# A change to a kernel

A Trainium2 kernel in raw Bass. Each change is traced through the code before it is run; then its result is given, and at the end why.

## The inputs

From the reference program:

~~~python
kernel_name = 'mk_flamingo_gated_d2_seqx_r4_99f862'
~~~

The reference program's inputs, by name, type and shape:

~~~text
x: float32 [4, 512, 512]
ctx_2048: float32 [4, 512, 512]
g_xattn: float32 [2]
g_ffn: float32 [2]
L0_ffn_w_gate: float32 [512, 8]
L0_ffn_wi_0: float32 [8, 512, 256]
L0_ffn_wi_1: float32 [8, 512, 256]
L0_ffn_wo: float32 [8, 256, 512]
L1_xattn_decay: float32 []
L1_xattn_W_in: float32 [512, 512]
L1_xattn_b_in: float32 [512]
L1_xattn_W_out: float32 [512, 512]
L1_xattn_b_out: float32 [512]
L1_xattn_gamma: float32 [512]
L1_xattn_beta: float32 [512]
L1_ffn_Wr: float32 [512, 64]
L1_ffn_router_bias: float32 [64]
L1_ffn_Wg: float32 [64, 512, 128]
L1_ffn_Wu: float32 [64, 512, 128]
L1_ffn_Wd: float32 [64, 128, 512]
L1_ffn_Sg: float32 [2, 512, 512]
L1_ffn_Su: float32 [2, 512, 512]
L1_ffn_Sd: float32 [2, 512, 512]
~~~

## The kernel

This version passes the check below. Parts that the changes do not touch are left out, as marked.

~~~python
from contextlib import ExitStack
import concourse.bass as bass
from concourse import mybir
F32 = mybir.dt.float32
F32R = mybir.dt.float32r
BF16 = mybir.dt.bfloat16
I32 = mybir.dt.int32
U32 = mybir.dt.uint32
ALU = mybir.AluOpType
ACT = mybir.ActivationFunctionType
AX = mybir.AxisListType
P = 128
B, SEQ, D = 4, 512, 512
TILES = B * SEQ // P
TPB = SEQ // P
DB = D // P
HEAD = 64
E0, M0 = 8, 256
E1, H1, TOP1, CAP1 = 64, 128, 4, 128
NSH, HSH = 2, 512
# ... lines 21 to 26 left out
W_RING = 12
# ... lines 28 to 33 left out
def need(eng, sem, value, alone=0):
    if not isinstance(value, int):
        if alone:
            eng.wait_ge(sem, alone)
        eng.wait_ge(sem, value)
    elif value > 0:
        eng.wait_ge(sem, value)
# ... lines 41 to 44 left out
def valid(*tiles, n=TILES):
    return all(not isinstance(k, int) or 0 <= k < n for k in tiles)
def steps(eng, step, n, ring, lead, tail):
    first, last = max(-(-lead // ring), -(-4 // ring)), (n - lead) // ring
# ... lines 49 to 55 left out
def build(nc, A, out):
    ctx = ExitStack()
    with ctx:
        def sb(name, shape, dt=F32, c=ctx, side=None):
            return c.enter_context(nc.sbuf_tensor(name, shape, dt, side=side))
        bank = [ctx.enter_context(nc.psum_tensor(f"bank{n}", [P, 512], F32)) for n in range(8)]
# ... lines 62 to 65 left out
        before = sb("before", [P, P], BF16)
        iota_e = sb("iota_e", [P, E1])
        base0 = sb("base0", [P, E0])
        base1 = sb("base1", [P, E1])
        rowid = sb("rowid", [P, 1])
        gates = sb("gates", [P, 4])
# ... lines 72 to 78 stand in the diff
        power1 = sb("power", [P, TPB])
        tokens1 = sb("tokens", [P, TILES], I32)
        chosen1 = sb("chosen1", [P, E1], BF16)
        tab0 = nc.dram_tensor("tab0", (TAB0_ROWS, D), F32, kind="Internal").ap()
        ytab0 = nc.dram_tensor("ytab0", (L0_TILES * P, D), F32, kind="Internal").ap()
        tab1 = nc.dram_tensor("tab1", (E1 * CAP1, XW), F32, kind="Internal").ap()
        sums1 = nc.dram_tensor("sums1", (B * SEQ, D), F32, kind="Internal").ap()
        out_rows = out.rearrange("b t d -> (b t) d")
        out_begun = ctx.enter_context(nc.semaphore("out_begun"))
        arena0 = ExitStack()
        later = ExitStack()
        with arena0:
# ... lines 91 to 99 left out
            held = ExitStack()
# ... lines 101 to 110 left out
            staged = ExitStack()
# ... lines 112 to 115 left out
        with later:
            with staged:
# ... lines 118 to 120 left out
                T["s_w1"] = [staged.enter_context(nc.semaphore(f"m1_loaded_{n}")) for n in range(W_RING)]
                T["w_sd"] = sb("w_sd", [P, NSH, DB, HSH], F32, later, "right")
                T["flat_hi"], T["flat_lo"] = (sb(n, [P, DB, SEQ], F32R, later, "right") for n in ("flat_hi", "flat_lo"))
                splits = ExitStack()
                T["w_hi"], T["w_lo"] = (sb(n, [P, NSH, 2, DB * HSH], F32R, splits, "right") for n in ("w_hi", "w_lo"))
                def ring():
                    splits.close()
                    T["w1"] = sb("m1_w", [P, W_RING - 3, 3, D], F32, later, "right")
# ... lines 129 to 131 left out
def attention(nc, A, T):
    c = ExitStack()
    with c:
        def sb(name, shape, dt=F32):
            return c.enter_context(nc.sbuf_tensor(name, shape, dt))
        def sem(name):
            return c.enter_context(nc.semaphore(name))
        x_sb, bank = T["x_sb"], T["bank"]
        ident, identb, onesb, before = T["ident"], T["identb"], T["onesb"], T["before"]
# ... lines 141 to 185 left out
        slots = usum[:, 2 * TILES:4 * TILES]
        iota_i = iota_e[0:1, 0:L0_TILES]
        bin_col, woutT = T["bin_col"], T["summary"]
        parts = ExitStack()
        k_hi, k_lo, q_parts = (parts.enter_context(nc.sbuf_tensor(n, [P, 2, 2, D], F32R)) for n in ("k_hi", "k_lo", "q_parts"))
        parts.close()
# ... lines 192 to 237 left out
        def _(sp):
# ... lines 239 to 257 left out
            def behind(u):
# ... lines 259 to 263 left out
                for n in range(2):
                    chunk = t1[u * 2 + n] if isinstance(u, int) else \
                        t1[bass.ds(u * 2 + n, 1)].rearrange("o p r d -> p (o r) d")
                    sp.dma_start(chunk, zeros[:].unsqueeze(1).broadcast_to(
                        [P, E1 * CAP1 // (ZERO_CHUNKS * P), XW])).then_inc(s_zero1, 16)
# ... lines 269 to 296 left out
        def _(pool):
# ... lines 298 to 329 left out
            for i in range(-3, TILES + 3):
# ... lines 331 to 341 left out
                if valid(i + 2):
                    s = i % 2
                    need(pool, q_split, i + 2)
                    nc.gpsimd.tensor_scalar(q[:], x_sb[:, i + 2, :], ln1[:, s, 0:1], ln1[:, s, 1:2],
                                            ALU.mult, ALU.add).then_inc(q_ready, 1)
# ... lines 347 to 357 left out
                cols = [n for n, k in enumerate((i - 1, i + 3)) if valid(k)]
# ... lines 359 to 492 left out
        def _(act):
# ... lines 494 to 496 left out
            def step(i, u, odd):
                s, o = odd, 1 - odd
                for b in range(4):
# ... lines 500 to 506 left out
                    if b == 0 and valid(i - 1):
# ... lines 508 to 510 left out
                        nc.scalar.copy(attn[HEAD:P, :], pO[o * 2 + 1][0:HEAD, :]).then_inc(sums_ready, 1)
# ... lines 512 to 516 left out
                    if b == 0 and valid(i - 2):
                        need(act, xnT_full, i - 1)
                        nc.scalar.copy(xnT[:].rearrange("p d t -> p (d t)"), pT[:]).then_inc(xnT_ready, 1)
# ... lines 520 to 539 left out
            nc.scalar.copy(urow[:], pM[0:B, :]).then_inc(urow_ready, 1)
# ... lines 541 to 543 left out
        def _(dve):
            dve.wait_ge(consts_ready, 1)
            def state_weights():
# ... lines 547 to 551 left out
                nc.vector.tensor_tensor_scan(crow, kdec[:].broadcast_to([1, SEQ]), invt[:].broadcast_to([1, SEQ]),
                                             0.0, ALU.mult, ALU.add).then_inc(crow_ready, 1)
# ... lines 554 to 596 left out
            def step(i, u, odd):
# ... lines 598 to 600 left out
                cols = [n for n, k in enumerate((i - 1, i + 3)) if valid(k)]
# ... lines 602 to 695 left out
def mixture0(nc, A, T):
    c = ExitStack()
    with c:
        def sb(name, shape, dt=F32):
            return c.enter_context(nc.sbuf_tensor(name, shape, dt))
        def sem(name):
            return c.enter_context(nc.semaphore(name))
        bank, ident, tinfo, w01, wo0 = T["bank"], T["ident"], T["tinfo"], T["w01"], T["wo0"]
# ... lines 704 to 708 left out
        x_hi, x_lo = (sb(f"m0_xT_{n}", [P, 2, DB, P], F32R) for n in ("hi", "lo"))
        up_hi, up_lo = (sb(f"m0_up_{n}", [P, DB, 2 * M0], F32R) for n in ("hi", "lo"))
        dn_hi, dn_lo = (sb(f"m0_down_{n}", [P, MB, D], F32R) for n in ("hi", "lo"))
        act_g = sb("m0_silu", [P, M0])
        inter = sb("m0_inter", [P, 2, M0])
        in_hi, in_lo = (sb(f"m0_interT_{n}", [P, 2, MB, P], F32R) for n in ("hi", "lo"))
# ... lines 715 to 719 left out
        dn_hi_ready, dn_lo_ready = sem("down_hi_ready"), sem("down_lo_ready")
        half_used, h_full, g_ready = sem("up_half_used"), sem("h_full"), sem("g_ready")
        in_ready, inT_full, inT_ready = sem("in_ready"), sem("inT_full"), sem("inT_ready")
        dn_used, y_full, y_ready = sem("down_block_used"), sem("y_full"), sem("y_ready")
        pX, pH, pI, pY = bank[0:2], bank[2:4], bank[4:6], bank[6:8]
# ... lines 725 to 760 left out
        def _(pool):
# ... lines 762 to 765 left out
            def step(i, u, q):
                e = expert(pool, tinfo, i)
                for m in range(MB):
                    need(pool, dn_hi_ready, i * MB + (m + 1))
                    nc.gpsimd.tensor_tensor(dn_lo[:, m, :], row(wo0, e * MB + m), dn_hi[:, m, :],
                                            ALU.subtract).then_inc(dn_lo_ready, 1)
            steps(pool, step, N, RING, 0, 0)
        @block.tensor
        def _(pe):
            def step(i, u, q):
# ... lines 776 to 783 left out
                def up(half):
                    need(pe, up_lo_ready, 2 * i + (half + 1))
                    for d in range(half * HALF, half * HALF + HALF):
                        for part, (x, w) in enumerate(((x_hi, up_hi), (x_lo, up_hi), (x_hi, up_lo))):
                            last = nc.tensor.matmul(pH[s][:], x[:, s, d, :], w[:, d, :], start=(d == 0 and part == 0),
                                                    stop=(d == DB - 1 and part == 2))
# ... lines 790 to 802 left out
                if valid(i - 1, n=N):
                    need(pe, inT_ready, i)
                    need(pe, y_ready, i - 2)
                    for m in range(MB):
                        need(pe, dn_lo_ready, (i - 1) * MB + (m + 1))
                        for part, (h, w) in enumerate(((in_hi, dn_hi), (in_lo, dn_hi), (in_hi, dn_lo))):
                            last = nc.tensor.matmul(pY[o][:], h[:, o, m, :], w[:, m, :], start=(m == 0 and part == 0),
                                                    stop=(m == MB - 1 and part == 2))
                        last.then_inc(y_full if m == MB - 1 else dn_used, 1)
                if isinstance(i, int) and i == -1:
                    pe.wait_ge(mrow_ready, 1)
                    for n in range(DB):
                        last = nc.tensor.transpose(pY[1][:, n * B:n * B + B], mrow[:, n * P:n * P + P], ident[0:B, 0:B])
                    last.then_inc(mrow_full, 1)
            pe.wait_ge(T["s_win"], 16)
            for n in range(DB):
                last = nc.tensor.matmul(pY[0][0:B, :], ucol[:, n, :], winT[:, n, :], start=(n == 0), stop=(n == DB - 1))
# ... lines 820 to 822 left out
        def _(act):
            act.wait_ge(T["s_w0"], 16 * 3 * E0)
            def first_half(i):
                need(act, half_used, i)
                e = expert(act, tinfo, i)
                nc.scalar.copy(up_hi[:, 0:HALF, :], blocks(w01, e * DB, HALF)).then_inc(up_hi_ready, 1)
                return e
            def second_half(e):
                nc.scalar.copy(up_hi[:, HALF:DB, :], blocks(w01, e * DB + HALF, HALF)).then_inc(up_hi_ready, 1)
            second_half(first_half(0))
            nc.scalar.activation(act_g[0:1, 0:1], ident[0:1, 0:1], ACT.Silu)
            def step(i, u, q):
                s, o = q % 2, 1 - q % 2
                if valid(i + 1, n=N):
                    need(act, xT_full, i + 2)
                    need(act, h_full, i)
                    nc.scalar.copy(x_hi[:, o].rearrange("p d t -> p (d t)"), pX[o][:]).then_inc(x_hi_ready, 1)
                    e = first_half(i + 1) if valid(i, n=N) else None
                if valid(i, n=N):
                    need(act, h_full, i + 1)
                    need(act, in_ready, i)
                    nc.scalar.activation(act_g[:], pH[s][:, 0:M0], ACT.Silu).then_inc(g_ready, 1)
                if valid(i + 1, n=N) and valid(i, n=N):
                    second_half(e)
                if valid(i, n=N):
                    e = expert(act, tinfo, i)
                    for m in range(MB):
                        need(act, y_full if m == MB - 1 else dn_used, i)
                        nc.scalar.copy(dn_hi[:, m, :], row(wo0, e * MB + m)).then_inc(dn_hi_ready, 1)
                if valid(i - 1, n=N):
                    need(act, y_full, i)
                    need(act, stored[o], (u * (RING // 2) + (q - 1) // 2) * 16)
                    nc.scalar.copy(y[:, o, :], pY[o][:]).then_inc(y_ready, 1)
            steps(act, step, N, RING, 1, 1)
        @block.vector
        def _(dve):
            def split_up(i, e, half):
                at = slice(half * HALF, half * HALF + HALF)
                need(dve, up_hi_ready, 2 * i + (half + 1))
                nc.vector.tensor_tensor(up_lo[:, at, :], blocks(w01, e * DB + half * HALF, HALF), up_hi[:, at, :],
                                        ALU.subtract).then_inc(up_lo_ready, 1)
            def step(i, u, q):
                s, o = q % 2, 1 - q % 2
                if valid(i - 1, n=N):
                    need(dve, inT_full, i)
                    need(dve, y_full, i - 2)
                    hi = in_hi[:, o].rearrange("p m t -> p (m t)")
                    nc.vector.tensor_copy(hi, pI[o][:, 0:M0])
                    dve.drain()
                    nc.vector.tensor_tensor(in_lo[:, o].rearrange("p m t -> p (m t)"), pI[o][:, 0:M0], hi,
                                            ALU.subtract).then_inc(inT_ready, 1)
                if valid(i + 1, n=N):
                    need(dve, x_hi_ready, i + 2)
                    nc.vector.tensor_tensor(x_lo[:, o].rearrange("p d t -> p (d t)"), pX[o][:],
                                            x_hi[:, o].rearrange("p d t -> p (d t)"), ALU.subtract).then_inc(x_lo_ready, 1)
                if isinstance(i, int) and i == -1:
                    dve.wait_ge(mrow_full, 2)
                    nc.vector.tensor_tensor(mstate[:], pY[1][:, 0:DB * B].rearrange("p (n b) -> p n b", b=B),
# ... lines 881 to 884 left out
                if valid(i, n=N):
                    need(dve, g_ready, i + 1)
                    need(dve, inT_full, i - 1)
                    nc.vector.tensor_tensor(inter[:, s, :], act_g[:], pH[s][:, M0:2 * M0],
                                            ALU.mult).then_inc(in_ready, 1)
# ... lines 890 to 895 left out
            nc.vector.tensor_copy(mrow, pY[0][0:B, :]).then_inc(mrow_ready, 1)
# ... lines 897 to 900 left out
def middle(nc, A, T):
    c = ExitStack()
    with c:
        def sb(name, shape, dt=F32):
            return c.enter_context(nc.sbuf_tensor(name, shape, dt))
        def sem(name):
            return c.enter_context(nc.semaphore(name))
        x_sb, bank, ident, onesb, before = T["x_sb"], T["bank"], T["ident"], T["onesb"], T["before"]
        gates, iota_e, summary = T["gates"], T["iota_e"], T["summary"]
        flat_hi, flat_lo, w_hi, w_lo = T["flat_hi"], T["flat_lo"], T["w_hi"], T["w_lo"]
# ... lines 911 to 913 left out
        pY = pG + pU
# ... lines 915 to 918 left out
        flatTt = z.rearrange("p j (d t) -> p j d t", d=DB)
        wr = sb("wr", [P, DB, E1])
        bias_r = sb("bias_r", [P, E1])
# ... lines 922 to 930 left out
        logits = sb("logits1", [P, TPB, E1])
# ... lines 932 to 934 left out
        onehot = sb("onehot1", [P, TPB, TOP1, E1], BF16)
        pair = sb("pair1", [P, TPB, 2, E1], BF16)
        mask = sb("mask1", [P, TPB, E1], BF16)
        chosen = T["chosen1"]
        junk = sb("junk1", [P, TPB * TOP1, E1])
        posf = sb("posf", [P, TPB * TOP1])
        woutT, mstate = summary, T["mstate"]
# ... lines 942 to 957 left out
        gathered = [sem(f"y0_gathered_{j}") for j in range(TPB)]
        beta_ready, wexp_ready = sem("beta_ready"), sem("wexp_ready")
        x2_ready, y_ready, xb_ready = (sem(n) for n in ("x2_ready", "ysum_ready", "x_beta_ready"))
# ... lines 961 to 966 stand in the diff
        less_max, exp_ready = sem("less_max"), sem("weights_exp_ready")
        wt1, wsum = sb("wt1", [P, TPB, TOP1]), sb("wsum", [P, TPB])
        tokens = T["tokens1"]
# ... lines 970 to 974 left out
        def turned(j):
            return pX[j % 2]
        def chunk(g, n, half=0):
            return half * SharedExperts.CHUNKS + n if g == 0 else (g + 1) * SharedExperts.CHUNKS + n
# ... lines 979 to 986 left out
        def logits_of(j):
            return pL[:, j * E1:j * E1 + E1]
        def places_of(j):
            return pC[:, j * E1:j * E1 + E1]
        def by_tile(t):
            return t[:].rearrange("p (j k) -> p j k", j=TPB)
        def split_weights(ops, eng, n):
            w, s = SPLITS[n]
            eng.wait_ge(hi_ready, n + 1)
            return ops.tensor_tensor(w_lo[:, NSH - 1 - s, w, :], stage[w][:, s, :], w_hi[:, s, w, :], ALU.subtract)
# ... lines 997 to 1009 left out
        def _(pool):
# ... lines 1011 to 1014 left out
            def gather(n, tiles):
                for j in tiles:
# ... lines 1017 to 1024 left out
            def dispatch(g, tiles):
                pool.wait_ge(slot_ready, g + 1)
                for j in tiles:
                    for k in range(TOP1):
                        nc.gpsimd.indirect_dma_start(
                            T["tab1"], bass.IndirectOffsetOnAxis(slot1[:, j, k:k + 1], 0), flat[:, j, :], None,
                            bounds_check=E1 * CAP1 - 1, oob_is_err=False).then_inc(scattered, 16)
# ... lines 1032 to 1038 left out
            def keep_low(n):
                for j in range(TPB):
                    pool.wait_ge(fT_ready, TPB * n + j + 1)
                    cols = slice(j * P, j * P + P)
                    nc.gpsimd.tensor_tensor(flat_lo[:, :, cols], flatTt[:, j], flat_hi[:, :, cols],
                                            ALU.subtract).then_inc(fT_kept, 1)
# ... lines 1045 to 1070 left out
        def _(pe):
# ... lines 1072 to 1094 left out
            def transposed(g, j):
                need(pe, flat_ready, g * TPB + (j + 1))
                if g == 0 and j == 0:
                    pe.wait_ge(summary_ready, B)
                if j >= 2:
                    need(pe, fT_ready, g * TPB + (j - 1))
                for d in range(DB):
                    last = nc.tensor.transpose(turned(j)[:, d * P:d * P + P], flat[:, j, d * P:d * P + P], ident[:])
                last.then_inc(fT_full, 1)
            def logit(g, j):
                need(pe, fT_ready, g * TPB + (j + 1))
                if j == 0:
                    need(pe, mask_ready, g)
                for d in range(DB):
                    last = nc.tensor.matmul(logits_of(j), flatTt[:, j, d, :], wr[:, d, :],
# ... lines 1110 to 1136 left out
            def step(g):
                for half, cols in halves(g):
                    for n in range(SharedExperts.CHUNKS):
                        if with_shared(g):
                            if n == 0:
                                need(pe, fT_kept, g * TPB + (half + 1) * 2 if g == 0 else g * TPB + TPB)
                            gate, up = gate_up(g, n)
                            split = (lo_ready, NSH + 1 + n // (HSH // P)) if g == 0 and half == 0 and n in (0, 4) else None
                            shared.up(pe, chunk(g, n, half), n, gate, up, cols, fresh=(half == 0 and n < 2), split=split)
# ... lines 1146 to 1160 left out
                for j in range(TPB):
                    if g == 0 and j == 0:
                        pe.wait_ge(sd_loaded, 16 * NSH)
                    if with_down(g):
                        shared.down(pe, g, j, pY, chunk(g, SharedExperts.CHUNKS - 1, 1) + 1)
# ... lines 1166 to 1174 left out
        def _(act):
# ... lines 1176 to 1179 left out
            def first_part(which):
                for w, s in which:
                    nc.scalar.copy(w_hi[:, s, w, :], stage[w][:, s, :]).then_inc(hi_ready, 1)
# ... lines 1183 to 1189 left out
            def summary_rows(bs):
                for b in bs:
                    act.wait_ge(rows_full, b + 1)
                    nc.scalar.copy(summary[:, b, :], row_bank[b][:]).then_inc(summary_ready, 1)
            def flat_tile(g, j):
                nc.scalar.activation(flat[:, j, 0:D], x_sb[:, g * TPB + j, :], ACT.Identity,
                                     scale=lnf[:, j, 0:1], bias=lnf[:, j, 1:2]).then_inc(flat_ready, 1)
            def turn(g, j):
# ... lines 1198 to 1203 stand in the diff
            diagonals(0)
            diagonals(1)
            first_part(SPLITS[1:2])
# ... lines 1207 to 1209 left out
            act.wait_ge(gate_loaded, 16 * NSH)
            first_part(SPLITS[NSH:NSH + 1])
            summary_rows(range(2, B))
# ... lines 1213 to 1220 stand in the diff
                    for n in range(SharedExperts.CHUNKS):
                        if with_shared(g):
                            shared.gate(act, chunk(g, n, half), n, gate_up(g, n)[0], cols)
                        if g == 0 and half == 1 and n == 1:
                            exp_weights(0)
                        if g == 0 and half == 0 and n == 4:
                            for j in range(2, TPB):
                                act.wait_ge(lnf_ready, j + 1)
                                flat_tile(0, j)
                        if g == 0 and half == 0 and n == 5:
                            for j in range(2, TPB):
                                turn(0, j)
                        if prepared(g) and half == len(halves(g)) - 1 and n == SharedExperts.CHUNKS - 1:
                            act.wait_ge(lnf_ready, (g + 2) * TPB)
                            for j in range(TPB):
                                flat_tile(g + 1, j)
                if prepared(g):
                    for j in range(TPB):
                        turn(g + 1, j)
# ... lines 1240 to 1243 left out
        def _(dve):
            nc.vector.tensor_tensor(wtmp[:, 0, :], top0[:, :, 1], top0[:, :, 0], ALU.subtract).then_inc(wexp_ready, 1)
            def split(n):
# ... lines 1247 to 1252 left out
            nc.vector.tensor_scalar(wmix[:, :, 0], wtmp[:, 0, :], gates[:, 2:3], None, ALU.mult)
            dve.drain()
            nc.vector.tensor_tensor(wmix[:, :, 1], wmix[:, :, 0], wtmp[:, 1, :], ALU.mult).then_inc(wexp_ready, 1)
# ... lines 1256 to 1258 left out
            def scale_beta():
                dve.wait_ge(affine_loaded, 32)
                nc.vector.tensor_scalar(beta[:], beta[:], gates[:, 1:2], None, ALU.mult).then_inc(beta_ready, 1)
            def choose(g):
                need(dve, lg_full, g * TPB + TPB)
                nc.vector.tensor_tensor(logits[:], pL[:, 0:TPB * E1].rearrange("p (j e) -> p j e", j=TPB),
                                        bias_r[:].unsqueeze(1).broadcast_to([P, TPB, E1]), ALU.add)
# ... lines 1266 to 1271 left out
                nc.vector.tensor_tensor(wt1[:], m8[:, :, 0:TOP1], m8[:, :, 0:1].broadcast_to([P, TPB, TOP1]),
                                        ALU.subtract).then_inc(less_max, 1)
                dve.drain()
            def mark(g):
                nc.vector.tensor_copy(idxf[:], i8[:, :, 0:TOP1])
                dve.drain()
                shape = [P, TPB * TOP1, E1]
# ... lines 1279 to 1284 left out
            def find(g):
                need(dve, pos_full, g + 1)
                nc.vector.tensor_tensor(junk[:].rearrange("p (j k) e -> p j k e", j=TPB), onehot[:],
                                        pC[:, 0:TPB * E1].rearrange("p (j e) -> p j e", j=TPB).unsqueeze(2).broadcast_to(
                                            [P, TPB, TOP1, E1]), ALU.mult).then_inc(pos_read, 1)
# ... lines 1290 to 1292 left out
            def place(g):
                nc.vector.tensor_scalar(drop[:], posf[:], float(CAP1), float(E1 * CAP1), ALU.is_ge, ALU.mult)
                nc.vector.scalar_tensor_tensor(by_tile(slotf), idxf[:], float(CAP1), by_tile(posf), ALU.mult, ALU.add)
# ... lines 1296 to 1302 left out
                nc.vector.tensor_scalar(wsum[:], wsum[:], gates[:, 3:4], None, ALU.mult)
                dve.drain()
                nc.vector.tensor_tensor(flat[:, :, D + 1 + TOP1:D + 1 + 2 * TOP1], wt1[:],
                                        wsum[:].unsqueeze(2).broadcast_to([P, TPB, TOP1]), ALU.mult)
# ... lines 1307 to 1310 left out
            def scale_and_bias(ln, ready):
                nc.vector.tensor_copy(ln[:, :, 0], rstd[:])
                nc.vector.scalar_tensor_tensor(ln[:, :, 1], mv[:, :, 0], -1.0, rstd[:], ALU.mult,
                                               ALU.mult).then_inc(ready, TPB)
            def measure(tiles=tuple(range(TPB))):
                dve.drain()
                for j in tiles:
                    nc.vector.bn_aggr(mv[:, j, :], bn[:, j, :])
                dve.drain()
                a, z_ = tiles[0], tiles[-1] + 1
# ... lines 1321 to 1323 left out
            def statistics(k, tiles=tuple(range(TPB))):
                measure(tiles)
                rooted(k)
            def combine(g, j):
                t = (g + 1) * TPB + j
                dve.wait_ge(gathered[j], (g + 2) * 32)
                for k in range(2):
                    last = nc.vector.scalar_tensor_tensor(row(x_sb, t), y0[:, j, k, :], row(wmix, t)[:, k:k + 1],
                                                          row(x_sb, t), ALU.mult, ALU.add)
# ... lines 1333 to 1336 left out
            def attend(g):
                rooted(stat(g, 1))
                nc.vector.tensor_scalar(rstd[:], rstd[:], gates[:, 1:2], None, ALU.mult)
                for j in range(TPB):
                    nc.vector.scalar_tensor_tensor(z[:, j, :], z[:, j, :], mv[:, j, 0:1], gamma[:],
                                                   ALU.subtract, ALU.mult)
            def attended(g):
                dve.drain()
                for j in range(TPB):
                    t = (g + 1) * TPB + j
                    dve.wait_ge(xb_ready, t - TPB + 1)
# ... lines 1348 to 1357 stand in the diff
                    dve.wait_ge(gathered[0], 16 * 2)
                for j in tiles:
                    if a == 0:
                        split(j)
                    dve.wait_ge(x2_full, j + 1)
                    nc.vector.bn_stats(bn[:, j, :], x2_bank[j][:])
                measure(tiles)
# ... lines 1365 to 1367 left out
                for j in tiles:
                    dve.wait_ge(summary_ready, 1)
                    nc.vector.scalar_tensor_tensor(z[:, j, :], x2_bank[j][:], rstd[:, j:j + 1], summary[:, 0, :],
                                                   ALU.mult, ALU.add).then_inc(y_made, 1)
                dve.drain()
                for j in tiles:
                    nc.vector.bn_stats(bn[:, j, :], z[:, j, :])
            def attend_to(a):
                tiles = (a, a + 1)
                statistics(first_stat(a, 1), tiles)
                nc.vector.tensor_scalar(rstd[:, a:a + 2], rstd[:, a:a + 2], gates[:, 1:2], None, ALU.mult)
                for j in tiles:
                    nc.vector.scalar_tensor_tensor(z[:, j, :], z[:, j, :], mv[:, j, 0:1], gamma[:],
                                                   ALU.subtract, ALU.mult)
            def take_in(a):
                tiles = (a, a + 1)
                dve.drain()
                for j in tiles:
                    dve.wait_ge(x2b_full, j + 1)
                    nc.vector.scalar_tensor_tensor(x_sb[:, j, :], z[:, j, :], rstd[:, j:j + 1], x2_bank[j][:],
                                                   ALU.mult, ALU.add).then_inc(x3_ready, 1)
                if a:
                    product(0, 2)
                dve.drain()
                for j in tiles:
                    nc.vector.bn_stats(bn[:, j, :], x_sb[:, j, :])
                measure(tiles)
                if a:
                    product(0, 3)
                rooted(first_stat(a, 2))
                nc.vector.tensor_copy(lnf[:, a:a + 2, 0], rstd[:, a:a + 2])
                nc.vector.scalar_tensor_tensor(lnf[:, a:a + 2, 1], mv[:, a:a + 2, 0], -1.0, rstd[:, a:a + 2],
                                               ALU.mult, ALU.mult).then_inc(lnf_ready, 2)
            def product(g, n, half=0):
                shared.product(dve, chunk(g, n, half), n, gate_up(g, n)[1], halves(g)[half][1])
            def made(g):
# ... lines 1404 to 1406 left out
                else:
                    dve.wait_ge(fT_kept, TPB * (g + 1))
                for j in range(TPB):
                    t = (g + 1) * TPB + j
                    nc.vector.scalar_tensor_tensor(z[:, j, :], row(x_sb, t), rstd[:, j:j + 1], summary[:, g + 1, :],
                                                   ALU.mult, ALU.add).then_inc(y_ready, 1)
# ... lines 1413 to 1427 left out
            def first_step():
# ... lines 1429 to 1431 left out
                split(2)
# ... lines 1433 to 1435 left out
                product(0, 0)
                attend_to(2)
                product(0, 1)
                split(3)
                take_in(2)
                combine(0, 0)
                product(0, 4)
                combine(0, 1)
                product(0, 5)
# ... lines 1445 to 1447 left out
                product(0, 6)
                combine(0, 3)
                product(0, 7)
# ... lines 1451 to 1454 left out
                product(0, 0, 1)
                mark(0)
                product(0, 1, 1)
                made(0)
                product(0, 2, 1)
                summed(0)
                product(0, 3, 1)
# ... lines 1462 to 1473 stand in the diff
                choose(1)
                mark(1)
            def step(g):
                for n in range(SharedExperts.CHUNKS):
                    if with_shared(g):
                        product(g, n)
# ... lines 1480 to 1505 left out
                for j in range(TPB):
                    if with_down(g):
                        shared.add(dve, g, j, g * TPB + j, pY)
# ... lines 1509 to 1516 left out
        def _(sp):
# ... lines 1518 to 1530 left out
            def store(g, ready, value):
                tiles = slice(g * TPB, g * TPB + TPB)
                sp.wait_ge(ready, value)
                sp.dma_start(T["out_rows"].rearrange("(t p) d -> p t d", p=P)[:, tiles, :],
                             x_sb[:, tiles, :]).then_inc(T["out_begun"], 16)
# ... lines 1536 to 1542 left out
            sp.wait_ge(fT_kept, TILES)
# ... lines 1544 to 1551 left out
            sp.wait_ge(shared.up_full, chunk(B - 1, SharedExperts.CHUNKS - 1) + 1)
# ... lines 1553 to 1563 left out
def load_rows(sp, T, e):
    sp.dma_start(row_slot(T, e % X_RING), T["tab1"][e * CAP1:(e + 1) * CAP1, :]).then_inc(T["s_w1"][e % W_RING], 16)
def load_expert(sp, A, T, n, e):
    slot = expert_slot(T, n)
    for k, name in enumerate(("L1_ffn_Wg", "L1_ffn_Wu", "L1_ffn_Wd")):
# ... lines 1569 to 1573 left out
def experts(nc, A, T):
    c = ExitStack()
    with c:
        def sb(name, shape, dt=F32):
            return c.enter_context(nc.sbuf_tensor(name, shape, dt))
        def sem(name):
            return c.enter_context(nc.semaphore(name))
        bank, ident = T["bank"], T["ident"]
        x_sb, hidden, w_sd = T["x_sb"], T["hidden"], T["w_sd"]
        RING = 8
        loaded = T["s_w1"]
        slots = [expert_slot(T, n) for n in range(W_RING)]
        up_w = [[t[:, k, :].rearrange("p (b h) -> p b h", b=DB) for k in range(2)] for t in slots]
# ... lines 1587 to 1589 left out
        META = 2 * RING
        token = sb("m1_token", [P, META], I32)
        weight = sb("m1_weight", [P, META])
        match = sb("m1_match", [P, TOP1])
# ... lines 1594 to 1608 stand in the diff
        rest_loaded, rest_ready, stored = sem("rest_loaded"), sem("rest_ready"), sem("out_stored")
        block = c.enter_context(nc.Block())
        def back_at(i):
            return divmod(i - BACK, CHUNKS) if 0 <= i - BACK < TPB * CHUNKS else None
        @block.sync
        def _(sp):
            for e in range(X_EARLY, X_RING - 1):
                load_rows(sp, T, e)
            for e in range(W_EARLY, W_RING - 1):
                load_expert(sp, A, T, e, e)
            for i in range(E1 + 1):
                e = i + X_RING - 1
                if e < E1:
                    need(sp, xT_full, i)
                    need(sp, y_ready, max(i - 1, min(i, 1)))
                    load_rows(sp, T, e)
                e = i + W_RING - 1
                if e < E1:
# ... lines 1627 to 1632 stand in the diff
            pool.wait_ge(T["out_begun"], 16 * B)
            for e in range(E1):
                if e >= SUMS:
                    pool.wait_ge(added[e % SUMS], 16 * (e // SUMS))
# ... lines 1637 to 1640 left out
            for s in range(SUMS):
                pool.wait_ge(added[s], 16 * E1 // SUMS)
            whole, part = (t.rearrange("(n p r) d -> n p (r d)", n=PARTS, p=P) for t in (T["out_rows"], T["sums1"]))
            for n in range(PARTS - 1):
                nc.gpsimd.dma_start(whole[n], part[n], max_dma_last_dim=2 * 4 * D, accum_op=ALU.add).then_inc(stored, 16)
# ... lines 1646 to 1650 left out
        def _(pe):
            for i in range(-1, E1 + 1):
                s, o = i % 2, 1 - i % 2
                if i + 1 < E1:
                    e = i + 1
                    pe.wait_ge(loaded[e % W_RING], 64 * (e // W_RING + 1))
# ... lines 1657 to 1661 left out
                if valid(i, n=E1):
                    pe.wait_ge(xT_ready, i + 1)
                    need(pe, h_ready, i - 1)
                    for k, w in enumerate(up_w[i % W_RING]):
                        for b in range(DB):
                            last = nc.tensor.matmul(pH[s][:, k * CAP1:(k + 1) * CAP1], w[:, b, :], xT[:, s, b, :],
                                                    start=(b == 0), stop=(b == DB - 1))
                    last.then_inc(h_full, 1)
                    if back_at(i):
# ... lines 1671 to 1673 left out
                        last = nc.tensor.matmul(pB[j % 2][:], hidden[:, n, j * P:j * P + P],
                                                w_sd[:, n // (HSH // P), n % (HSH // P), :],
                                                start=(n == 0), stop=(n == CHUNKS - 1))
                        if n == CHUNKS - 1:
                            last.then_inc(back_full, 1)
# ... lines 1679 to 1686 stand in the diff
                s, o = i % 2, 1 - i % 2
                if i + 1 < E1:
                    act.wait_ge(xT_full, i + 2)
                    need(act, h_full, i)
                    nc.scalar.copy(xT[:, o].rearrange("p d t -> p (d t)"), pX[o][:]).then_inc(xT_ready, 1)
                if valid(i, n=E1):
# ... lines 1693 to 1698 stand in the diff
                s, o = i % 2, 1 - i % 2
# ... lines 1700 to 1706 stand in the diff
                    nc.vector.tensor_copy(token[:, m:m + 1], r[:, 0:1].bitcast(I32))
                    dve.drain()
                    nc.vector.tensor_reduce(weight[:, m:m + 1], match[:], AX.X, ALU.add)
                    dve.drain()
                if i >= 1:
                    dve.wait_ge(y_full, i)
# ... lines 1713 to 1715 left out
                    nc.vector.tensor_scalar(y[:, (i - 1) % RING, :], pY[o][:], weight[:, m:m + 1], None,
                                            ALU.mult).then_inc(y_ready, 1)
                if back_at(i - 1) and back_at(i - 1)[1] == CHUNKS - 1:
# ... lines 1719 to 1722 left out
                    nc.vector.tensor_scalar(x_sb[:, (B - 1) * TPB + j, :], pB[j % 2][:], T["gates"][:, 3:4], None,
                                            ALU.mult).then_inc(back_read, 1)
            dve.wait_ge(rest_loaded, 16)
            nc.vector.tensor_tensor(rest[:], rest[:], x_sb[:, TILES - TPB:, :], ALU.add).then_inc(rest_ready, 1)
class SharedExperts:
    CHUNKS = NSH * HSH // P
    def __init__(self, nc, T, c, tag, hidden):
        self.nc, self.T = nc, T
        n = self.CHUNKS
        self.g = c.enter_context(nc.sbuf_tensor(f"sh_gate_{tag}", [P, 2, SEQ], F32))
        self.h = hidden
        self.up_full, self.g_ready, self.h_ready, self.y_full, self.y_read = (
            c.enter_context(nc.semaphore(f"sh_{s}_{tag}")) for s in ("up_full", "g_ready", "h_ready", "y_full", "y_read"))
    def up(self, pe, c, n, gate, up, cols, fresh, split=None):
        nc, T = self.nc, self.T
        s, at = n // (HSH // P), (n % (HSH // P)) * P
        if not fresh:
            need(pe, self.h_ready, c - 1)
        hi, lo = T["w_hi"][:, s], T["w_lo"][:, NSH - 1 - s]
        parts = (hi, T["flat_hi"]), (hi, T["flat_lo"]), (lo, T["flat_hi"])
        for k, out in ((1, up), (0, gate)):
            for part, (w, x) in enumerate(parts):
                if split and k == 0 and part == 2:
                    need(pe, *split)
                for d in range(DB):
                    wc = slice(d * HSH + at, d * HSH + at + P)
                    last = nc.tensor.matmul(out, w[:, k, wc], x[:, d, cols], start=(d == 0 and part == 0),
                                            stop=(d == DB - 1 and part == 2))
        last.then_inc(self.up_full, 1)
    def gate(self, act, c, n, gate, cols):
        need(act, self.up_full, c + 1)
        need(act, self.h_ready, c - 1)
        self.nc.scalar.activation(self.g[:, n % 2, cols], gate, ACT.Silu).then_inc(self.g_ready, 1)
    def product(self, dve, c, n, up, cols):
        need(dve, self.g_ready, c + 1)
        self.nc.vector.tensor_tensor(self.h[:, n, cols], self.g[:, n % 2, cols], up, ALU.mult).then_inc(self.h_ready, 1)
    def down(self, pe, r, j, pY, chunks):
        nc, sd = self.nc, self.T["w_sd"]
        need(pe, self.h_ready, chunks - 1)
        for n in range(self.CHUNKS):
            if j == 0 and n == self.CHUNKS - 1:
                need(pe, self.h_ready, chunks)
            s, b = n // (HSH // P), n % (HSH // P)
            last = nc.tensor.matmul(pY[j][:], self.h[:, n, j * P:j * P + P], sd[:, s, b, :],
                                    start=(n == 0), stop=(n == self.CHUNKS - 1))
        last.then_inc(self.y_full, 1)
    def add(self, dve, r, j, t, pY):
        x = row(self.T["x_sb"], t)
        need(dve, self.y_full, r * TPB + (j + 1))
        self.nc.vector.scalar_tensor_tensor(x, pY[j][:], self.T["gates"][:, 3:4], x, ALU.mult,
# ... lines 1773 to 1778 left out
def kernel(**inputs):
# ... lines 1780 to 1795 left out
    turned = arrays["in_ctx_2048"].reshape(TILES, 2, HEAD, TPB, P).transpose(0, 4, 1, 3, 2)
    arrays["in_ctx_by_column"] = np.ascontiguousarray(turned)
    A["ctx_by_column"] = nc.dram_tensor("in_ctx_by_column", turned.shape, F32, kind="ExternalInput").ap()
# ... lines 1799 to 1802 left out
~~~

## The check

Each version is built for the chip and then run in the instruction-level simulator with its race detector on. The run must end, and the outputs must be finite and agree with the reference within bounds. A version can fail by a data race, a semaphore race, a deadlock, NaN or inf, wrong values, a read of memory that it has not written, or a refusal by the build. The simulator fills memory that was never written with NaN and refuses most reads of bytes that still belong to an earlier tile.

## Change 1, to the kernel above

~~~diff
--- before.py
+++ after.py
@@ -72,7 +72,10 @@
         top0 = sb("top0", [P, TILES, 2])
         slot0 = sb("slot0", [P, TILES, 2], I32)
         take0 = sb("take0", [P, TILES, 2], I32)
-        summary = sb("summary", [P, B, D])
+        shared_space = ExitStack()
+        summary = sb("summary", [P, B, D], F32, shared_space)
+        shared_space.close()
+        split_space = sb("split_space", [P, B * D], F32R)
         mstate = sb("mstate", [P, DB, B])
         tinfo = sb("tinfo", [1, L0_TILES, 2], I32)
         bin_col = sb("bin_col", [P, DB])
@@ -961,6 +964,7 @@
         bout_loaded, affine_loaded = sem("b_out_loaded"), sem("gamma_beta_loaded")
         x3_ready, lnf_ready, flat_ready = sem("x3_ready"), sem("lnf_ready"), sem("flat_ready")
         fT_full, fT_ready, fT_kept = sem("flatT_full"), sem("flatT_ready"), sem("flatT_kept")
+        fT_rounded = sem("flatT_rounded")
         lg_full, mask_ready, pos_full, pos_read = (sem(n) for n in (
             "lg1_full", "mask1_ready", "pos1_full", "pos1_read"))
         slot_ready, scattered = sem("slot1_ready"), sem("flat_scattered")
@@ -1198,6 +1202,14 @@
                 need(act, fT_full, g * TPB + (j + 1))
                 nc.scalar.copy(flat_hi[:, :, j * P:j * P + P], turned(j)[:].rearrange("p (d t) -> p d t", d=DB))
                 nc.scalar.copy(flatTt[:, j].rearrange("p d t -> p (d t)"), turned(j)[:]).then_inc(fT_ready, 1)
+            def turn_first(tiles):
+                for j in tiles:
+                    need(act, fT_full, j + 1)
+                    nc.scalar.copy(flat_hi[:, :, j * P:j * P + P],
+                                   turned(j)[:].rearrange("p (d t) -> p d t", d=DB)).then_inc(fT_rounded, 1)
+                for j in tiles:
+                    act.wait_ge(fT_kept, j + 1)
+                    nc.scalar.copy(flatTt[:, j].rearrange("p d t -> p (d t)"), turned(j)[:]).then_inc(fT_ready, 1)
             act.wait_ge(T["s_ws"], 16 * NSH)
             first_part(SPLITS[0:1])
             act.wait_ge(wexp_ready, 3)
@@ -1213,8 +1225,7 @@
             for j in range(2):
                 act.wait_ge(lnf_ready, j + 1)
                 flat_tile(0, j)
-            for j in range(2):
-                turn(0, j)
+            turn_first((0, 1))
             first_part(SPLITS[NSH + 1:])
             def step(g):
                 for half, cols in halves(g):
@@ -1348,10 +1359,14 @@
                     nc.vector.scalar_tensor_tensor(row(x_sb, t), z[:, j, :], rstd[:, j:j + 1], row(x_sb, t),
                                                    ALU.mult, ALU.add).then_inc(x3_ready, 1)
             def keep(j):
-                dve.wait_ge(fT_ready, j + 1)
                 cols = slice(j * P, j * P + P)
-                nc.vector.tensor_tensor(flat_lo[:, :, cols], flatTt[:, j], flat_hi[:, :, cols],
-                                        ALU.subtract).then_inc(fT_kept, 1)
+                if j < 2:
+                    dve.wait_ge(fT_rounded, j + 1)
+                    exact = turned(j)[:].rearrange("p (d t) -> p d t", d=DB)
+                else:
+                    dve.wait_ge(fT_ready, j + 1)
+                    exact = flatTt[:, j]
+                nc.vector.tensor_tensor(flat_lo[:, :, cols], exact, flat_hi[:, :, cols], ALU.subtract).then_inc(fT_kept, 1)
             def mix_in(a):
                 tiles = (a, a + 1)
                 if a == 0:
@@ -1462,12 +1477,12 @@
                 find(0)
                 product(0, 4, 1)
                 place(0)
+                product(0, 5, 1)
                 attend(0)
-                product(0, 5, 1)
+                product(0, 6, 1)
                 attended(0)
-                product(0, 6, 1)
+                product(0, 7, 1)
                 settled(0)
-                product(0, 7, 1)
                 flattened(0)
                 for j in range(TPB):
                     shared.add(dve, 0, j, j, pY)
@@ -1594,15 +1609,20 @@
         xT = T["y0"][:, TPB - 1].rearrange("p k (b t) -> p k b t", b=DB)
         spare = sb("m1_gh", [P, 4, CAP1])
         g, h = spare[:, 0:2], spare[:, 2:4]
+        split = T["split_space"]
+        down_hi = split[:, 0:2 * D].rearrange("p (s d) -> p s d", s=2)
+        down_lo = split[:, 2 * D:4 * D].rearrange("p (s d) -> p s d", s=2)
+        h_hi, h_lo = (sb(f"m1_h_{n}", [P, 2, CAP1], F32R) for n in ("hi", "lo"))
         y = sb("m1_y", [P, RING, D])
         added = [sem(f"m1_added_{n}") for n in range(SUMS)]
         xT_full, xT_ready, h_full, g_ready, h_ready = (sem(n) for n in (
             "m1_xT_full", "m1_xT_ready", "m1_h_full", "m1_g_ready", "m1_h_ready"))
         y_full, y_ready = sem("m1_y_full"), sem("m1_y_ready")
+        down_hi_ready, down_lo_ready = sem("m1_down_hi_ready"), sem("m1_down_lo_ready")
         back_full, back_read = sem("shared_back_full"), sem("shared_back_read")
         pX, pH, pY, pB = bank[0:2], bank[2:4], bank[4:6], bank[6:8]
         CHUNKS = SharedExperts.CHUNKS
-        BACK = 4
+        BACK = E1 - 4 - TPB * CHUNKS
         PARTS = 4
         tables = T["sums1"], T["out_rows"]
         rest = T["summary"]
@@ -1627,6 +1647,7 @@
                     need(sp, y_full, i)
                     load_expert(sp, A, T, e % W_RING, e)
             sp.wait_ge(added[0], 16 * E1 // SUMS)
+            sp.wait_ge(y_full, E1)
             sp.dma_start(rest[:], T["sums1"].rearrange("(t p) d -> p t d", p=P)[:, TILES - TPB:, :]).then_inc(rest_loaded, 16)
         @block.gpsimd
         def _(pool):
@@ -1679,8 +1700,10 @@
                 if valid(i - 1, n=E1):
                     pe.wait_ge(h_ready, i)
                     need(pe, y_ready, i - 2)
-                    nc.tensor.matmul(pY[o][:], h[:, o, :], slots[(i - 1) % W_RING][:, 2, :],
-                                     start=True, stop=True).then_inc(y_full, 1)
+                    pe.wait_ge(down_lo_ready, i)
+                    for part, (a, w) in enumerate(((h_hi, down_hi), (h_lo, down_hi), (h_hi, down_lo))):
+                        last = nc.tensor.matmul(pY[o][:], a[:, o, :], w[:, o, :], start=(part == 0), stop=(part == 2))
+                    last.then_inc(y_full, 1)
         @block.scalar
         def _(act):
             for i in range(-1, E1):
@@ -1693,6 +1716,9 @@
                     act.wait_ge(h_full, i + 1)
                     need(act, h_ready, i - 1)
                     nc.scalar.activation(g[:, s, :], pH[s][:, 0:CAP1], ACT.Silu).then_inc(g_ready, 1)
+                    act.wait_ge(loaded[i % W_RING], 64 * (i // W_RING + 1))
+                    need(act, y_full, i - 1)
+                    nc.scalar.copy(down_hi[:, s, :], slots[i % W_RING][:, 2, :]).then_inc(down_hi_ready, 1)
         @block.vector
         def _(dve):
             for i in range(E1 + 1):
@@ -1700,7 +1726,14 @@
                 if i < E1:
                     dve.wait_ge(g_ready, i + 1)
                     need(dve, y_full, i - 1)
-                    nc.vector.tensor_tensor(h[:, s, :], g[:, s, :], pH[s][:, CAP1:2 * CAP1], ALU.mult).then_inc(h_ready, 1)
+                    nc.vector.tensor_tensor(h[:, s, :], g[:, s, :], pH[s][:, CAP1:2 * CAP1], ALU.mult)
+                    dve.drain()
+                    nc.vector.tensor_copy(h_hi[:, s, :], h[:, s, :])
+                    dve.drain()
+                    nc.vector.tensor_tensor(h_lo[:, s, :], h[:, s, :], h_hi[:, s, :], ALU.subtract).then_inc(h_ready, 1)
+                    dve.wait_ge(down_hi_ready, i + 1)
+                    nc.vector.tensor_tensor(down_lo[:, s, :], slots[i % W_RING][:, 2, :], down_hi[:, s, :],
+                                            ALU.subtract).then_inc(down_lo_ready, 1)
                     r, m = about[i % X_RING], i % META
                     nc.vector.scalar_tensor_tensor(match[:], r[:, 1:1 + TOP1], T["iota_e"][:, i:i + 1],
                                                    r[:, 1 + TOP1:1 + 2 * TOP1], ALU.is_equal, ALU.mult)
~~~

### Trace

1. The diff, in order.
- `build`: `summary` (8192 bytes per partition) is taken from `shared_space`, which is closed. `split_space`, F32R, 2048 elements or 8192 bytes, comes next.
- `middle`: new semaphore `fT_rounded`. ACT gets `turn_first((0, 1))` in place of two `turn(0, j)`.
- DVE `keep(j)` reads the PSUM bank `turned(j)` for j < 2.
- DVE tail of `first_step`: products 5, 6 and 7 of half 1 each move one place earlier.
- `experts`: `down_hi`, `down_lo` in `split_space`; new `h_hi`, `h_lo`; two semaphores; `BACK` changes from 4; SP gains a `y_full` wait; PE does three F32R products per expert; ACT and DVE produce the parts.

2. Allocation. `parts` in `attention` already opens and closes tensors to share bytes. Sizes are equal, so `split_space` fits exactly where `summary` was. Do both hold live data together? `summary` is last read inside `middle`, in `made`. In `experts` the same bytes are `down_hi`, `down_lo` and later `rest`. `split[:, 0:2*D]` covers elements 0 to 1023 and the other slice 1024 to 2047, so the halves are disjoint. The `T` construction is in omitted lines; every top-level name used through it keeps its local name, and the printed lines do not decide how `split_space` enters it.

3. `rest` against the split. Can the DMA into `rest` overwrite parts in use? SP waits `y_full` >= 64. That is the last down matmul, which follows `pe.wait_ge(down_lo_ready, 64)`; that follows DVE's wait on `down_hi_ready` 64. All writers and readers of the region precede the DMA.

4. `turn_first`. ACT: wait `fT_full` 1, read pX[0] into `flat_hi`, `fT_rounded`=1; wait `fT_full` 2, read pX[1], `fT_rounded`=2; wait `fT_kept` 1, read pX[0] into `flatTt`, `fT_ready`=1; wait `fT_kept` 2, read pX[1], `fT_ready`=2. DVE: wait `fT_rounded` 1, read pX[0], `fT_kept`=1; wait 2, read pX[1], `fT_kept`=2. The Trainium skill's PSUM page says any two engines on one bank and quadrant at once collide, two reads included. On pX[0] the order is ACT, DVE, ACT, each through a semaphore; pX[1] likewise. Overlaps pair different banks.

5. Overwriting those banks. `transposed(0, 2)` needs `fT_ready` 1, which now comes after the DVE read. `transposed(0, 3)` needs 2. Both closed. `up` reads `flat_hi` after `fT_kept` 2, and `keep` itself waited for the rounding of both tiles. `logit` reads `flatTt` after `fT_ready`. `exact` has the same values as the copy, shape [128, 4, 128]; one PSUM input and one SBUF input are legal for VectorE, and the output is SBUF.

6. A cycle through ACT? ACT now holds before `first_part(SPLITS[NSH + 1:])`, the fourth `hi_ready`. DVE's `split(3)` needs `hi_ready` 4. `product(0, 0)` needs PE's first `up`, which needs `fT_kept` 2, so both `keep` calls must precede `product(0, 0)`. `split(3)` is printed after it, and `split(2)` needs only 3, already given. `keep(0)` no longer needs `fT_ready`. No cycle in the printed order. For j = 2 and 3 the old `turn` and wait remain, with `fT_ready` 3 and 4 after 1 and 2.

7. `flatTt` is a view of `z`. ACT's later write of `z[:, 0:2]` follows `take_in(0)` through `lnf_ready`. DVE's next whole write of `z`, `made(0)`, follows the first choice, which needs all logits, hence all `fT_ready`. Ordered.

8. DVE reordering. `product(0, 5, 1)` needs ACT's gate for chunk 13 and PE's `up`; those need `h_ready` of earlier chunks only. `product(0, 7, 1)` needs gate 15; ACT issues it before `act.wait_ge(lnf_ready, 8)`, so moving it before `settled(0)` cannot wait on `settled`. Earlier products free PE sooner. Is a separator lost? `settled(0)` and `flattened(0)` become adjacent where a product stood; their bodies are in the omitted lines, so a read of a fresh result there cannot be decided here. `attended` opens with `dve.drain()`.

9. Experts, ACT. For i = 0: wait `loaded[0]` 64, `need(act, y_full, -1)` is empty, copy to slot 0, `down_hi_ready`=1. For i = 2: `y_full` >= 1 says expert 0, the last user of slot 0, is done. For i = 63: `y_full` >= 62, expert 61 done. `loaded[3]` must be 64*6 = 384, which PE itself awaited before the transposes that `h_full` follows. Later increments of `loaded[i % 12]`: weights of i + 12 need `y_full` i + 1, after ACT's wait. Its rows go out after a `y_ready` given in DVE step i or later when X_RING is at most 12; that product follows `down_hi_ready` i + 1. So the new wait is ordered before them.

10. Experts, DVE. `h` is written, drained, copied to `h_hi`, drained, subtracted, and `h_ready` fires on the last. The drains close the same-engine reads after writes. `y_full` >= i - 1 guards slot s of `h_hi`, `h_lo` and `down_lo`. The weight slot is read by ACT and DVE before `down_lo_ready`, PE waits for that before `y_full`, and SP reloads on `y_full`: closed.

11. Experts, PE. Step i does `up(i)` and then the down of i - 1, waiting `h_ready` i and `down_lo_ready` i, both from DVE step i - 1. DVE step i later waits `y_full` i, which needs nothing from DVE beyond step i - 1. At i = 64, both reach 64. No cycle. The products hi·hi + lo·hi + hi·lo accumulate in one bank with start on part 0 and stop on part 2. All operands are F32R, written as F32R, and the dropped lo·lo term is tiny.

12. `BACK` = 64 - 4 - 32 = 28, so the back chunks run at i = 28 to 59; DVE takes the last at i = 60, within its range to 64 and before the final `rest` add. Could `hidden` or `w_sd` be overwritten by then? The old range reached i = 35, while the 12-slot ring already wraps from i = 1, so each ring slot had already been reloaded during use. `x_sb` is written later than before, which only loosens it against the store.

13. Space grows by `h_hi` and `h_lo`, 1024 bytes each, in `experts`; the total cannot be formed.

14. The riskiest new access is DVE's read of pX[0] between two ACT reads, closed by `fT_rounded` and `act.wait_ge(fT_kept, j + 1)`. The aliased `rest` load is closed by `sp.wait_ge(y_full, E1)`. What stays open is the omitted body of `flattened`, the `T` lines and space. The forecast is a pass.

Verdict before the run: it passes the check (chance of passing: 80 in 100).

### Result

The version passed the check. It also gave the right result on a Trainium2 chip.

## Why change 1 passed

A near version failed with a data race:

~~~text
PsumBankConflict: PSUM bank conflict (core 0): DVE READ(bank0) and the earlier Activation READ(bank0) both use PSUM bank 0, partitions 0-31, and nothing orders them: the earlier instruction is Activation instruction #596 and engine DVE is only synchronized with Activation instructions through #594.
Prior Instruction I-7281 : ACT TensorCopy out=[dt.float32@stage_up_set:[[4160, 128], [1, 512]]] in=[dt.float32@bank0_set:[[512, 128], [1, 512]]]  update:S[flatT_ready]++1
[cut]
~~~

From that version to this one:

~~~diff
--- before.py
+++ after.py
@@ -1103,6 +1103,4 @@
                 if j >= 2:
                     need(pe, fT_ready, g * TPB + (j - 1))
-                    if g == 0:
-                        need(pe, fT_kept, j - 1)
                 for d in range(DB):
                     last = nc.tensor.transpose(turned(j)[:, d * P:d * P + P], flat[:, j, d * P:d * P + P], ident[:])
@@ -1211,4 +1209,5 @@
                                    turned(j)[:].rearrange("p (d t) -> p d t", d=DB)).then_inc(fT_rounded, 1)
                 for j in tiles:
+                    act.wait_ge(fT_kept, j + 1)
                     nc.scalar.copy(flatTt[:, j].rearrange("p d t -> p (d t)"), turned(j)[:]).then_inc(fT_ready, 1)
             act.wait_ge(T["s_ws"], 16 * NSH)
@@ -1241,5 +1240,6 @@
                                 flat_tile(0, j)
                         if g == 0 and half == 0 and n == 5:
-                            turn_first((2, 3))
+                            for j in range(2, TPB):
+                                turn(0, j)
                         if prepared(g) and half == len(halves(g)) - 1 and n == SharedExperts.CHUNKS - 1:
                             act.wait_ge(lnf_ready, (g + 2) * TPB)
@@ -1360,8 +1360,12 @@
                                                    ALU.mult, ALU.add).then_inc(x3_ready, 1)
             def keep(j):
-                dve.wait_ge(fT_rounded, j + 1)
                 cols = slice(j * P, j * P + P)
-                nc.vector.tensor_tensor(flat_lo[:, :, cols], turned(j)[:].rearrange("p (d t) -> p d t", d=DB),
-                                        flat_hi[:, :, cols], ALU.subtract).then_inc(fT_kept, 1)
+                if j < 2:
+                    dve.wait_ge(fT_rounded, j + 1)
+                    exact = turned(j)[:].rearrange("p (d t) -> p d t", d=DB)
+                else:
+                    dve.wait_ge(fT_ready, j + 1)
+                    exact = flatTt[:, j]
+                nc.vector.tensor_tensor(flat_lo[:, :, cols], exact, flat_hi[:, :, cols], ALU.subtract).then_inc(fT_kept, 1)
             def mix_in(a):
                 tiles = (a, a + 1)
~~~

The weakest place is the PSUM bank behind `turned(j)` for tiles 0 and 1. ACT reads it for `flat_hi`, DVE's `keep(j)` now reads it directly, and ACT reads it again for `flatTt`. The first pair is ordered by `dve.wait_ge(fT_rounded, j + 1)`. The second is ordered by `act.wait_ge(fT_kept, j + 1)`, so the ACT copy that raises `fT_ready` starts only after DVE's subtract has completed. PE's refill for tiles 2 and 3 waits on `fT_ready` 1 and 2, and so comes behind the DVE read as well.

The near version lacked that ACT wait, and its `keep` waited only on `fT_rounded`. Its message names DVE READ(bank0) and an earlier Activation READ(bank0), a TensorCopy that updates `flatT_ready`. DVE was synchronized with Activation only through #594, and the copy was #596. That is the second ACT read; likely tile 0, since the message gives no tile. The wait on `fT_kept` for PE in that version did not restrain ACT.

The deciding rule is on the Trainium skill's PSUM page and in the message alike: two engines may not touch one bank and quadrant at once, reads included. In this version tiles 2 and 3 avoid the issue, because `keep` reads `flatTt` after `fT_ready`.

The trace in hindsight. The forecast was right. Step 4 decided it: it found the ACT, DVE, ACT sequence on each bank and the wait that closes its second link, the one whose absence the near run reports. Step 5 closed the refill by PE. Step 2 rested on left-out lines for how `T` passes `split_space`, step 8 left the bodies of `settled` and `flattened` open, step 9 assumed an `X_RING` of at most 12, and step 13 left the space total unformed. The pass settles the `T` entry and the space. The simulator run and the correct chip result show no fault from the moved products, though an unseen hazard in those bodies is not excluded by one chip run.

To carry over. When a second engine begins to read a PSUM bank between two reads by another engine, check for a semaphore wait on both sides of the new read, since two reads of one bank and quadrant also collide.
